# A change to a kernel

A Trainium2 kernel in raw Bass. Each change is traced through the code before it is run; then its result is given, and at the end why.

## The inputs

From the reference program:

~~~python
kernel_name = 'mk_conv_seq_d2_conv_nchw64_4b49e2'
~~~

The reference program's inputs, by name, type and shape:

~~~text
x: float32 [8, 64, 128, 128]
L0_conv_Wq: float32 [64, 64]
L0_conv_bq: float32 [64]
L0_conv_Wk: float32 [64, 64]
L0_conv_bk: float32 [64]
L0_conv_dw0: float32 [64, 1, 5, 1]
L0_conv_bdw0: float32 [64]
L0_conv_pw0: float32 [64, 64]
L0_conv_bpw0: float32 [64]
L0_conv_g0: float32 [64]
L0_conv_be0: float32 [64]
L0_conv_dw1: float32 [64, 1, 1, 5]
L0_conv_bdw1: float32 [64]
L0_conv_pw1: float32 [64, 64]
L0_conv_bpw1: float32 [64]
L0_conv_g1: float32 [64]
L0_conv_be1: float32 [64]
L0_conv_Wh: float32 [64, 128]
L0_conv_bh: float32 [64]
L0_conv_Wo: float32 [64, 64]
L0_conv_bo: float32 [64]
L0_conv_Wp: float32 [64, 64]
L0_conv_bp: float32 [64]
L0_conv_gn: float32 [64]
L0_conv_bn_: float32 [64]
L1_conv_in_proj_w: float32 [256, 64]
L1_conv_conv_w: float32 [128, 4]
L1_conv_conv_b: float32 [128]
L1_conv_x_proj_w: float32 [36, 128]
L1_conv_dt_proj_w: float32 [128, 4]
L1_conv_dt_proj_b: float32 [128]
L1_conv_A_log: float32 [128, 16]
L1_conv_D: float32 [128]
L1_conv_out_proj_w: float32 [64, 128]
L1_conv_proj_w: float32 [64, 64]
L1_conv_proj_b: float32 [64]
L1_conv_ln_g: float32 [64]
L1_conv_ln_b: float32 [64]
~~~

## The kernel

This version passes the check below. Parts that the changes do not touch are left out, as marked.

~~~python
import math
from contextlib import ExitStack
import numpy as np
import concourse.bass as bass
from concourse import mybir
F32 = mybir.dt.float32
BF16 = mybir.dt.bfloat16
ALU = mybir.AluOpType
ACT = mybir.ActivationFunctionType
AX = mybir.AxisListType
LN_EXP = "natural_log_exp_and_others"
P = 128
B, C, H, W = 8, 64, 128, 128
HP, WP = H // 2, W // 2
N = HP * WP
# ... lines 16 to 22 stand in the diff
TAPS = 4
EPS = 1e-5
INV_STD = float(1.0 / np.sqrt(1.0 + 1e-5))
TILES = B * H * W // TB
TPI = TILES // B
PAIRS = TPI // 2
# ... lines 29 to 35 stand in the diff
    ("bpw0", 64, 1), ("g1", 64, 1), ("be1", 64, 1), ("bpw1", 64, 1), ("bo", 128, 64),
    ("gn", 128, 64), ("bn", 128, 64), ("gavg", 64, 64), ("eps", 128, 1),
# ... lines 38 to 45 left out
    _o += _c
NCOL = _o
# ... lines 48 to 54 stand in the diff
        def psum(name):
            return ctx.enter_context(nc.psum_tensor(name, [P, TB], F32))
        def sem(name):
            return ctx.enter_context(nc.semaphore(name))
# ... lines 59 to 64 stand in the diff
        xb = sb("xb", [P, PADH * WP])
# ... lines 66 to 82 stand in the diff
        rden = sb("rden", [P, 4])
# ... lines 84 to 92 left out
        gapf = sb("gapf", [P, 1])
        dwq = sb("dwq", [P, 5])
        woq = sb("woq", [64, 2 * C - 1])
        bov = sb("bov", [P, 2 * C - 1])
        gq = sb("gq", [64, C - 1])
        sbr = sb("sbr", [64, 2])
        pws = sb("pws", [64, 2, 64])
# ... lines 100 to 117 stand in the diff
        pooled = [sem(f"pooled{i}") for i in range(2)]
        tap_v = sem("tap_v")
        tap_x = sem("tap_x")
        tap_h = sem("tap_h")
        setup_v = sem("setup_v")
        setup_p = sem("setup_p")
# ... lines 124 to 133 stand in the diff
        v_mm = sem("v_mm")
# ... lines 135 to 149 stand in the diff
        o_done = sem("o_done")
        zt_mm = sem("zt_mm")
        z_step = sem("z_step")
        var_done = sem("var_done")
        ln_step = sem("ln_step")
# ... lines 155 to 157 left out
        def queries(p, ch, lo=0, hi=P):
            return qlast[p][lo:hi, :] if ch == NQ - 1 else qf[lo:hi, ch * TB:ch * TB + TB]
        block = ctx.enter_context(nc.Block())
# ... lines 161 to 172 stand in the diff
                        for h in range(2):
                            sp.dma_start(xin[s][64 * h:64 * h + 64, :, :].rearrange("p h w -> p (h w)"),
                                         x[b, :, bass.ds((c2 * 2 + s) * 2048, 2048)]).then_inc(x_in[s], 16)
            def store_zn(b, chunks):
                for j in chunks:
                    s = j % 2
                    sp.wait_ge(zn_ready[s], b * (NQ // 2) + j // 2 + 1)
# ... lines 180 to 190 stand in the diff
            for s in range(2):
                sp.wait_ge(zn_out[s], 16 * B * NQ // 2)
            sp.wait_ge(pads_out, 16 * (1 + TAIL // 64))
        @block.gpsimd
        def _(pool):
            pool.memset(zeros[:, :], 0.0).then_inc(zeroed, 1)
            pool.memset(xb[:, :], 0.0).then_inc(zeroed, 1)
# ... lines 198 to 209 stand in the diff
                        pool.wait_ge(x_in[s], (b * 4 + c2 + 1) * 32)
                        pool.wait_ge(pooled[1 - s], (b * 4 + c2 + s) * 2)
                        pool.tensor_tensor(rowsum[:, :, :], xin[s][:, 0:16:2, :], xin[s][:, 1:16:2, :],
                                           ALU.add).then_inc(rows_added, 1)
                        pool.wait_ge(rows_added, (b * 4 + c2) * 2 + s + 1)
                        pool.tensor_tensor(xv[:, bass.ds(2 + c * 8, 8), :], rowsum[0:64, :, 0:W:2],
# ... lines 216 to 221 stand in the diff
                pool.wait_ge(ph_mm, b * NQ)
                pool.wait_ge(setup_v, 4)
# ... lines 224 to 243 stand in the diff
                dve.tensor_scalar(sbr[:, i:i + 1], w(f"g{i}"), INV_STD, None, ALU.mult).then_inc(setup_v, 1)
            dve.wait_ge(setup_v, 4)
# ... lines 246 to 252 left out
            dve.tensor_scalar(bqq[:, 0:1], st[1][:, 0:1], w("bh"), C ** -0.5, ALU.add, ALU.mult).then_inc(setup_v, 1)
            dve.tensor_copy(bov[:, 0:C], w("bo")).then_inc(setup_v, 1)
            dve.wait_ge(setup_p, 3)
# ... lines 256 to 286 stand in the diff
                dve.wait_ge(z_step, g * 9 + 1)
                for qb in range(4):
                    vq = vv[p][:, j * 4 + qb, 0:C]
                    dve.scalar_tensor_tensor(z[:, qb, :], zt[:, qb, 0:C], rden[:, qb:qb + 1], vq,
                                             ALU.mult, ALU.add).then_inc(z_step, 1)
                for qb in range(4):
                    dve.wait_ge(z_step, g * 9 + 2 + qb)
                    dve.bn_stats(stats[:, qb, :], z[:, qb, :]).then_inc(z_step, 1)
                dve.wait_ge(z_step, g * 9 + 9)
# ... lines 296 to 301 stand in the diff
                    dve.tensor_scalar(zn1[:, qb, :], z[:, qb, :], mv[:, qb, 0:1], rstd[:, qb:qb + 1],
                                      ALU.subtract, ALU.mult).then_inc(ln_step, 1)
                dve.wait_ge(ln_step, g * 5 + 4)
# ... lines 305 to 310 left out
            def mean(b):
                for s in range(2):
                    dve.wait_ge(pooled[s], (b + 1) * 8)
                dve.wait_ge(tg_ready, b * 2 * NQ)
                dve.tensor_reduce(gsum[0:64, :], xv[:, 2:2 + HP, :], AX.XY, ALU.add).then_inc(gap_v, 1)
                dve.wait_ge(gap_v, b * 3 + 1)
# ... lines 317 to 398 stand in the diff
                act.copy(osb[:, :], ob[:, :]).then_inc(o_done, 1)
            def rstds(g):
                act.wait_ge(var_done, g * 4 + 4)
# ... lines 402 to 477 stand in the diff
            mm.then_inc(setup_p, 1)
            for i in range(2):
                mm = pe.matmul(st[1][:, 0:1], w(f"whT{i}"), tbr[:, i, 0:1], start=(i == 0), stop=(i == 1))
            mm.then_inc(setup_p, 1)
# ... lines 482 to 535 stand in the diff
                        for half in range(2):
# ... lines 537 to 587 stand in the diff
LAG = 3
# ... lines 589 to 595 left out
def mamba_phase(nc, zn, crow, small, sel, up, out):
    with ExitStack() as ctx:
        def sb(name, shape, dt=F32):
            return ctx.enter_context(nc.sbuf_tensor(name, shape, dt))
        def psum(name):
            return ctx.enter_context(nc.psum_tensor(name, [P, TB], F32))
        def sem(name):
            return ctx.enter_context(nc.semaphore(name))
        skip = AT["gavg"][0] - P
        wt = sb("m_small", [P, NCOL - skip])
        def w(name):
            o, r, c = AT[name]
            return wt[0:r, 0:P] if name == "ident" else wt[0:r, o - skip:o - skip + c]
# ... lines 609 to 654 left out
        small_in = sem("m_small_in")
        pe_passed = sem("m_pe_passed")
        pool_passed = sem("m_pool_passed")
# ... lines 658 to 669 left out
        v_mm = sem("m_v_mm")
# ... lines 671 to 831 left out
            dve.tensor_scalar(neg[:, :], w("ident")[0:64, 0:64], -1.0, None, ALU.mult).then_inc(ini_v, 1)
            dve.tensor_scalar(dskip[:, :], w("ident"), w("Dv"), None, ALU.mult).then_inc(ini_v, 1)
# ... lines 834 to 1025 left out
        def _(pe):
# ... lines 1027 to 1117 left out
            with pe.Fori(0, B) as b:
                with pe.Fori(0, PAIRS) as i:
                    for s in range(2):
# ... lines 1121 to 1124 left out
                        for n in range(K):
# ... lines 1126 to 1135 stand in the diff
    lo = np.floor(pos).astype(np.int32)
    hi = np.minimum(lo + 1, HP - 1)
    f = pos - lo.astype(np.float32)
# ... lines 1139 to 1149 left out
def constants():
    m = upsampling()
    colw = np.concatenate([m.T, m.T], 0)
    up = np.zeros((TPI + 4, P, 4, P), np.float32)
    for t in range(TPI + 4):
        for r, first in enumerate((-1, 0, 0, 1)):
            for half in range(2):
                row = 2 * (t % TPI) + first + half
                if 0 <= row < HP:
                    rows = slice(64 * half, 64 * half + 64)
                    up[t, rows, r] = m[4 * (t % TPI) + r, row] * colw[rows]
    sel = np.zeros((96, S, P), np.float32)
    for part in range(3):
# ... lines 1163 to 1171 stand in the diff
    from concourse.bass_utils import run_bass_kernel_spmd as _run
    a = {n: np.asarray(v) for n, v in inputs.items()}
    l0 = lambda n: a["L0_conv_" + n]
    l1 = lambda n: a["L1_conv_" + n]
# ... lines 1176 to 1182 stand in the diff
    wp_x[63, 0:64] = l0("bp")
    wp_x[63, 64] = 1
    tap = l1("conv_w")
    taps = lambda i, j: np.concatenate([np.broadcast_to(tap[:, i], (64, P)), np.broadcast_to(tap[:, j], (64, P))], 0)
# ... lines 1187 to 1193 stand in the diff
        "dw": np.concatenate([l0("dw0").reshape(64, 5), l0("dw1").reshape(64, 5)], 0),
        "bdw": col(np.concatenate([l0("bdw0"), l0("bdw1")])),
        "bq": twice(col(l0("bq"))), "bk": twice(col(l0("bk"))), "bh": twice(col(l0("bh"))),
# ... lines 1197 to 1204 left out
    small = np.zeros((P, NCOL), np.float32)
    for name, (o, r, c) in AT.items():
# ... lines 1207 to 1213 stand in the diff
    program(nc, *args, out)
    r = _run(nc, [arrays], core_ids=[0])
    return r.results[0]["out"].reshape(B, C, H, W)
~~~

## The check

Each version is built for the chip and then run in the instruction-level simulator with its race detector on. The run must end, and the outputs must be finite and agree with the reference within bounds. A version can fail by a data race, a semaphore race, a deadlock, NaN or inf, wrong values, a read of memory that it has not written, or a refusal by the build. The simulator fills memory that was never written with NaN and refuses most reads of bytes that still belong to an earlier tile.

## Change 1, to the kernel above

~~~diff
--- before.py
+++ after.py
@@ -16,7 +16,12 @@
 TB = 512
 NQ = N // TB
 KT = N // P
-MAX_ROW_T = 20
+S1_PER_PAIR = 3
+S1_FIRST = 8
+ROWS_AT = 12
+ROW_T = 28
+RSTD_T = 20
+ZT_BLOCK = 8
 PADH = HP + 4
 D = 128
 S = 16
@@ -29,7 +34,7 @@
 HEAD = 64
 TAIL = 576
 LAYOUT = [
-    ("ident", 128, 128), ("wqT", 64, 128), ("wkT", 64, 128), ("woT", 64, 64), ("wo", 64, 64), ("wp", 64, 64), ("basis", 64, 63), ("boK", 64, 128),
+    ("ident", 128, 128), ("wqk", 128, 128), ("woT", 64, 64), ("wo", 64, 64), ("wp", 64, 64), ("basis", 64, 63), ("boK", 64, 128),
     ("wpX", 128, 65),
     ("pw0", 64, 64), ("pw1", 64, 64), ("whT0", 64, 128), ("whT1", 64, 128), ("dw", 128, 5),
     ("bdw", 128, 1), ("bq", 128, 1), ("bk", 128, 1), ("bh", 128, 1), ("g0", 64, 1), ("be0", 64, 1),
@@ -48,7 +53,7 @@
 def operand(tile, name):
     o, r, c = AT[name]
     return tile[0:r, o:o + c]
-def attention_phase(nc, x, small, sel, zn):
+def attention_phase(nc, x, small, rows, zn):
     with ExitStack() as ctx:
         def sb(name, shape, dt=F32):
             return ctx.enter_context(nc.sbuf_tensor(name, shape, dt))
@@ -59,6 +64,7 @@
         last = AT["inT"][0]
         wt = sb("a_small", [P, last])
         w = lambda name: operand(wt, name)
+        erow = sb("erow", [P, P], BF16)
         zeros = sb("a_zeros", [P, C])
         xin = [sb(f"xin{i}", [P, 16, W]) for i in range(2)]
         rowsum = sb("rowsum", [P, 8, W])
@@ -66,17 +72,18 @@
         xv = xb[0:64, :].rearrange("p (h w) -> p h w", w=WP)
         xh = xb[64:128, :].rearrange("p (h w) -> p h w", w=WP + 4)
         yc = sb("yc", [P, N])
-        yg = sb("yg", [P, N])
+        yx = sb("yx", [P, TB])
         kt = [sb(f"kt{i}", [P, N]) for i in range(2)]
         qf = sb("qf", [P, N - TB])
         qlast = [sb(f"qlast{i}", [P, TB]) for i in range(2)]
-        ka = sb("ka", [P, N], BF16)
+        ka = [sb(f"ka{i}", [P, N], BF16) for i in range(2)]
         qh = sb("qh", [P, N], BF16)
         qm = sb("qm", [P, N], BF16)
         vv = [sb(f"vv{i}", [P, KT, 2 * C]) for i in range(2)]
         sg = [sb(f"sg{i}", [P, TB]) for i in range(2)]
         kb = sb("kb", [P, TB])
         prob = [sb(f"prob{i}", [P, TB]) for i in range(4)]
+        mneg = [sb(f"mneg{i}", [P, TB], BF16) for i in range(2)]
         mpart = sb("mpart", [P, 32])
         mq = sb("mq", [P, 4])
         osb = sb("osb", [P, TB])
@@ -100,18 +107,16 @@
         tbr = sb("tbr", [64, 2, 2])
         wc = sb("wc", [P, P])
         bqq = sb("bqq", [P, 2])
-        st = [psum(f"st{i}") for i in range(2)]
+        st = [psum(f"st{i}") for i in range(4)]
         s1 = [psum(f"s1{i}") for i in range(2)]
         ob = psum("ob")
-        rb = psum("rb")
-        zb = psum("zb")
-        vb = psum("vb")
-        zt = zb[:, 0:4 * (C + 1)].rearrange("p (q c) -> p q c", c=C + 1)
+        mb = psum("mb")
+        zt = mb[:, 0:4 * (C + 1)].rearrange("p (q c) -> p q c", c=C + 1)
         small_in = sem("a_small_in")
         pads_out = sem("pads_out")
         pe_passed = sem("a_pe_passed")
+        pool_passed = sem("a_pool_passed")
         dve_passed = sem("a_dve_passed")
-        pool_passed = sem("a_pool_passed")
         zeroed = sem("zeroed")
         x_in = [sem(f"x_in{i}") for i in range(2)]
         rows_added = sem("rows_added")
@@ -124,10 +129,9 @@
         setup_a = sem("setup_a")
         gap_v = sem("gap_v")
         tg_ready = sem("tg_ready")
-        q_mm = sem("q_mm")
-        k_mm = sem("k_mm")
+        qk_mm = sem("qk_mm")
         sig_done = sem("sig_done")
-        kb_done = [sem(f"kb_done{i}") for i in range(2)]
+        kb_done = sem("kb_done")
         kf_done = sem("kf_done")
         kh_done = sem("kh_done")
         ka_done = sem("ka_done")
@@ -135,15 +139,15 @@
         v_done = sem("v_done")
         gelu_done = sem("gelu_done")
         ph_mm = sem("ph_mm")
-        qf_done = [sem(f"qf_done{i}") for i in range(2)]
+        qf_done = sem("qf_done")
         qh_done = sem("qh_done")
         qm_done = sem("qm_done")
-        krow = sem("krow")
         s1_mm = sem("s1_mm")
         s1_max = sem("s1_max")
         mq_done = sem("mq_done")
         mrow_mm = sem("mrow_mm")
-        mrow_done = sem("mrow_done")
+        mh_done = sem("mh_done")
+        mneg_done = sem("mneg_done")
         st_mm = sem("st_mm")
         exp_done = sem("exp_done")
         pv_mm = sem("pv_mm")
@@ -161,12 +165,13 @@
         @block.sync
         def _(sp):
             sp.dma_start(wt[:, :], small[:, 0:last]).then_inc(small_in, 16)
+            sp.dma_start(erow[:, :], rows).then_inc(small_in, 16)
             sp.wait_ge(zeroed, 4)
             sp.dma_start(zn[0:HEAD, :], zeros[0:HEAD, :]).then_inc(pads_out, 16)
             for i in range(TAIL // 64):
                 o = HEAD + B * N + 64 * i
                 sp.dma_start(zn[o:o + 64, :], zeros[0:64, :]).then_inc(pads_out, 16)
-            def load_x(b, first):
+            def load_x(b):
                 with sp.Fori(0, 4) as c2:
                     for s in range(2):
                         sp.wait_ge(pooled[s], (b * 4 + c2) * 2)
@@ -180,11 +185,11 @@
                     dst = zn[bass.ds(HEAD + b * N + j * TB, TB), :]
                     sp.dma_start(dst.rearrange("(q p) c -> p q c", p=P),
                                  znb[s][:, :, :]).then_inc(zn_out[s], 16)
-            load_x(0, True)
-            load_x(1, False)
+            load_x(0)
+            load_x(1)
             with sp.Fori(0, B - 2) as b:
                 store_zn(b, range(NQ - 2))
-                load_x(b + 2, False)
+                load_x(b + 2)
                 store_zn(b, range(NQ - 2, NQ))
             for b in (B - 2, B - 1):
                 store_zn(b, range(NQ))
@@ -198,12 +203,7 @@
             for i in range(2):
                 pool.memset(vv[i][:, :, 2 * C - 1:2 * C], 1.0).then_inc(zeroed, 1)
             pool.wait_ge(zeroed, 4)
-            with pool.Fori(0, B) as b:
-                pool.wait_ge(tap_h, b * 5 * NQ)
-                pool.wait_ge(v_mm, b * NQ)
-                pool.wait_ge(tg_ready, b * 2 * NQ)
-                pool.wait_ge(tap_v, b * NQ * 5)
-                pool.sem_inc(pool_passed, 1)
+            def pooling(b):
                 with pool.Fori(0, 4) as c2:
                     for s in range(2):
                         c = c2 * 2 + s
@@ -216,6 +216,7 @@
                                            rowsum[0:64, :, 1:W:2], ALU.add).then_inc(pooled[s], 1)
                         pool.tensor_tensor(xh[:, bass.ds(c * 8, 8), 2:2 + WP], rowsum[64:128, :, 0:W:2],
                                            rowsum[64:128, :, 1:W:2], ALU.add).then_inc(pooled[s], 1)
+            def horizontal(b):
                 pool.wait_ge(pooled[0], (b + 1) * 8)
                 pool.wait_ge(pooled[1], (b + 1) * 8)
                 pool.wait_ge(gelu_done, b * NQ)
@@ -224,20 +225,44 @@
                 for ch in range(NQ):
                     part = slice(ch * TB, ch * TB + TB)
                     yh = yc[64:128, part].rearrange("p (h w) -> p h w", w=WP)
-                    yx = yg[64:128, part].rearrange("p (h w) -> p h w", w=WP)
+                    tx = yx[64:128, :].rearrange("p (h w) -> p h w", w=WP)
                     for k in range(5):
                         tap = dwq[64:128, k:k + 1].unsqueeze(2).broadcast_to([64, 8, WP])
-                        to = yh if k == 0 else yx
-                        if k >= 2:
+                        to = yh if k == 0 else tx
+                        if k >= 1:
                             pool.wait_ge(tap_h, (b * NQ + ch) * 5 + k)
                         pool.tensor_tensor(to, xh[:, ch * 8:ch * 8 + 8, k:k + WP], tap, ALU.mult)\
                             .then_inc(tap_h if k == 0 else tap_x, 1)
                         if k > 0:
                             pool.wait_ge(tap_x, (b * NQ + ch) * 4 + k)
                             pool.tensor_tensor(yh, yh, to, ALU.add).then_inc(tap_h, 1)
+            def rests(b, p):
+                for ch in range(NQ):
+                    cols = slice(ch * TB, ch * TB + TB)
+                    pool.wait_ge(qh_done, b * NQ + ch + 1)
+                    pool.wait_ge(ka_done, b * NQ + ch)
+                    pool.wait_ge(tap_h, (b + 1) * 5 * NQ)
+                    pool.sem_inc(pool_passed, 1)
+                    pool.tensor_tensor(qm[:, cols], queries(p, ch), qh[:, cols], ALU.subtract).then_inc(qm_done, 1)
+                    pool.wait_ge(kh_done, b * NQ + ch + 1)
+                    pool.wait_ge(qm_done, b * NQ + ch + 1)
+                    pool.tensor_tensor(ka[p][64:128, cols], kt[p][64:128, cols], ka[p][64:128, cols],
+                                       ALU.subtract).then_inc(ka_done, 1)
+            with pool.Fori(0, B // 2) as b2:
+                for p in range(2):
+                    b = b2 * 2 + p
+                    pool.wait_ge(tap_h, b * 5 * NQ)
+                    pool.wait_ge(v_mm, b * NQ)
+                    pool.wait_ge(tg_ready, b * 2 * NQ)
+                    pool.wait_ge(tap_v, b * NQ * 5)
+                    pool.wait_ge(ka_done, b * NQ)
+                    pool.sem_inc(pool_passed, 1)
+                    pooling(b)
+                    horizontal(b)
+                    rests(b, p)
         @block.vector
         def _(dve):
-            dve.wait_ge(small_in, 16)
+            dve.wait_ge(small_in, 32)
             dve.tensor_scalar(dwq[:, :], w("dw"), 0.25, None, ALU.mult).then_inc(setup_v, 1)
             dve.tensor_scalar(woq[:, 0:C], w("woT"), 0.25, None, ALU.mult).then_inc(setup_v, 1)
             for i in range(2):
@@ -256,31 +281,34 @@
             dve.tensor_copy(gq[:, :], s1[0][0:64, 0:C - 1]).then_inc(setup_v, 1)
             dve.wait_ge(setup_p, 5)
             dve.tensor_scalar(woq[:, C:2 * C - 1], s1[1][0:64, 0:C - 1], 0.25, None, ALU.mult).then_inc(setup_v, 1)
-            dve.tensor_copy(bov[:, C:2 * C - 1], vb[:, 0:C - 1]).then_inc(setup_v, 1)
-            def vertical(b, ch):
+            dve.tensor_copy(bov[:, C:2 * C - 1], mb[:, 0:C - 1]).then_inc(setup_v, 1)
+            def tap(b, ch, k):
                 yv = yc[0:64, bass.ds(ch * TB, TB)].rearrange("p (h w) -> p h w", w=WP)
-                for k in range(5):
-                    rows = xv[:, bass.ds(ch * 8 + k, 8), :]
-                    if k == 0:
-                        dve.wait_ge(gelu_done, b * NQ)
-                        dve.tensor_scalar(yv, rows, dwq[0:64, 0:1], None, ALU.mult).then_inc(tap_v, 1)
-                    else:
-                        dve.wait_ge(tap_v, (b * NQ + ch) * 5 + k)
-                        dve.scalar_tensor_tensor(yv, rows, dwq[0:64, k:k + 1], yv, ALU.mult,
-                                                 ALU.add).then_inc(tap_v, 1)
-            def maxima(g):
-                for t in range(32):
-                    dve.wait_ge(s1_mm, g * 32 + t + 1)
-                    dve.tensor_reduce(mpart[:, t:t + 1], s1[t % 2][:, :], AX.X, ALU.max).then_inc(s1_max, 1)
-                    if t % 8 == 7:
-                        qb = t // 8
-                        dve.wait_ge(s1_max, g * 32 + t + 1)
-                        if t == 7:
-                            dve.wait_ge(mrow_mm, g)
-                        dve.tensor_reduce(mq[:, qb:qb + 1], mpart[:, t - 7:t + 1], AX.X,
-                                          ALU.max).then_inc(mq_done, 1)
-            def normalise(b, p, j):
-                j2, s = j // 2, j % 2
+                rows_k = xv[:, bass.ds(ch * 8 + k, 8), :]
+                if k == 0:
+                    dve.wait_ge(ph_mm, b * NQ)
+                    dve.tensor_scalar(yv, rows_k, dwq[0:64, 0:1], None, ALU.mult).then_inc(tap_v, 1)
+                else:
+                    dve.wait_ge(tap_v, (b * NQ + ch) * 5 + k)
+                    dve.scalar_tensor_tensor(yv, rows_k, dwq[0:64, k:k + 1], yv, ALU.mult,
+                                             ALU.add).then_inc(tap_v, 1)
+            def maximum(g, t):
+                dve.wait_ge(s1_mm, g * 32 + t + 1)
+                dve.tensor_reduce(mpart[:, t:t + 1], s1[t % 2][:, :], AX.X, ALU.max).then_inc(s1_max, 1)
+                if t % 8 == 7:
+                    qb = t // 8
+                    dve.wait_ge(s1_max, g * 32 + t + 1)
+                    if t == 7:
+                        dve.wait_ge(mrow_mm, g)
+                    dve.tensor_reduce(mq[:, qb:qb + 1], mpart[:, t - 7:t + 1], AX.X,
+                                      ALU.max).then_inc(mq_done, 1)
+            def shift_row(g, par):
+                dve.wait_ge(mh_done, g + 1)
+                for lo in (32, 96):
+                    dve.scalar_tensor_tensor(mneg[par][lo:lo + 32, :], mb[lo:lo + 32, :], -1.0,
+                                             mneg[par][lo:lo + 32, :], ALU.mult,
+                                             ALU.subtract).then_inc(mneg_done, 1)
+            def quotients(b, p, j):
                 g = b * NQ + j
                 dve.wait_ge(zt_mm, g + 1)
                 dve.reciprocal(rden[:, :], zt[:, :, C]).then_inc(z_step, 1)
@@ -296,6 +324,9 @@
                 dve.sem_inc(dve_passed, 1)
                 for qb in range(4):
                     dve.bn_aggr(mv[:, qb, :], stats[:, qb, :]).then_inc(var_done, 1)
+            def normalise(b, j):
+                j2, s = j // 2, j % 2
+                g = b * NQ + j
                 dve.wait_ge(rstd_done, g + 1)
                 dve.wait_ge(var_done, g * 4 + 4)
                 for qb in range(4):
@@ -317,82 +348,79 @@
                 for half in range(2):
                     dve.tensor_scalar(gapf[64 * half:64 * half + 64, :], gsum[0:64, :], 1.0 / (16 * N), None,
                                       ALU.mult).then_inc(gap_v, 1)
-            def keys_queries(b, p):
-                kf = kt[p]
+            def keys_values(b, p, behind):
+                if behind is not None:
+                    for t in range(S1_FIRST):
+                        maximum(behind, t)
                 for ch in range(NQ):
                     g = b * NQ + ch
                     cols = slice(ch * TB, ch * TB + TB)
                     dve.wait_ge(sig_done, g + 1)
-                    dve.wait_ge(k_mm, g + 1)
+                    dve.wait_ge(qk_mm, g * 2 + 2)
                     dve.wait_ge(kf_done, g)
-                    dve.scalar_tensor_tensor(kb[:, :], s1[ch % 2][:, :], w("bk"), sg[ch % 2][:, :], ALU.add,
-                                             ALU.mult).then_inc(kb_done[ch % 2], 1)
-                    dve.wait_ge(kb_done[ch % 2], b * (NQ // 2) + ch // 2 + 1)
-                    dve.tensor_tensor(kf[:, cols], kb[:, :], kf[:, cols], ALU.add).then_inc(kf_done, 1)
+                    dve.scalar_tensor_tensor(kb[:, :], st[2 * (ch % 2) + 1][:, :], w("bk"), sg[ch % 2][:, :],
+                                             ALU.add, ALU.mult).then_inc(kb_done, 1)
+                    dve.wait_ge(kb_done, g + 1)
+                    dve.tensor_tensor(kt[p][:, cols], kb[:, :], kt[p][:, cols], ALU.add).then_inc(kf_done, 1)
+                    if behind is not None:
+                        for t in range(S1_FIRST + 3 * ch, S1_FIRST + 3 * ch + 3):
+                            maximum(behind, t)
                     dve.wait_ge(v_mm, g + 1)
                     dve.tensor_tensor(vv[p][:, ch * 4:ch * 4 + 4, 0:2 * C - 1],
-                                      vb[:, 0:4 * (2 * C - 1)].rearrange("p (t c) -> p t c", c=2 * C - 1),
+                                      mb[:, 0:4 * (2 * C - 1)].rearrange("p (t c) -> p t c", c=2 * C - 1),
                                       bov[:, :].unsqueeze(1).broadcast_to([P, 4, 2 * C - 1]), ALU.add)\
                        .then_inc(v_done, 1)
-                    if ch > 0:
-                        middle(g - 1, p, ch - 1)
-                        query_rest(b, p, ch - 1)
-                middle(b * NQ + NQ - 1, p, NQ - 1)
-                dve.wait_ge(ka_done, (b + 1) * NQ)
-                dve.memset(kf[64:65, :], 1.0).then_inc(krow, 1)
-                query_rest(b, p, NQ - 1)
-            def query_rest(b, p, ch):
-                cols = slice(ch * TB, ch * TB + TB)
-                dve.wait_ge(qh_done, b * NQ + ch + 1)
-                dve.tensor_tensor(qm[:, cols], queries(p, ch), qh[:, cols], ALU.subtract).then_inc(qm_done, 1)
-            def batch(b, p, first, more):
-                maxima(b * NQ + 1)
-                if not first:
-                    normalise(b - 1, 1 - p, NQ - 1)
-                taps = {1: (0, 1), 2: (2, 3), 3: (4, 5), 4: (6,), 5: (7,)}
-                for j in range(NQ - 2):
-                    maxima(b * NQ + j + 2)
-                    normalise(b, p, j)
-                    if more and j == 0:
-                        mean(b + 1)
-                    if more:
-                        for ch in taps.get(j, ()):
-                            vertical(b + 1, ch)
-                if more:
-                    keys_queries(b + 1, 1 - p)
-                    maxima(b * NQ + NQ)
-                normalise(b, p, NQ - 2)
-            def middle(g, p, ch):
-                cols = slice(ch * TB, ch * TB + TB)
-                dve.wait_ge(kh_done, g + 1)
-                dve.tensor_tensor(ka[64:128, cols], kt[p][64:128, cols], ka[64:128, cols],
-                                  ALU.subtract).then_inc(ka_done, 1)
+            def chunk(b, p, j, first, more):
+                g = b * NQ + j
+                before = not (first and j == 0)
+                pb, pp, pj = (b, p, j - 1) if j > 0 else (b - 1, 1 - p, NQ - 1)
+                deferred = more and j == NQ - 2
+                if deferred or (not more and j == NQ - 1):
+                    quotients(pb, pp, pj)
+                    if deferred:
+                        for ch in TAPS_AT.get(j, ()):
+                            for k in range(5):
+                                tap(b + 1, ch, k)
+                    normalise(pb, pj)
+                    if deferred:
+                        keys_values(b + 1, 1 - p, g + 1)
+                        shift_row(g + 1, (j + 1) % 2)
+                    return
+                todo = [(ch, k) for ch in TAPS_AT.get(j, ()) for k in range(5)] if more else []
+                for t in range(32):
+                    maximum(g + 1, t)
+                    if t == ZT_BLOCK and before:
+                        quotients(pb, pp, pj)
+                    if t > ZT_BLOCK and t % 2 == 0 and todo:
+                        tap(b + 1, *todo.pop(0))
+                if before:
+                    normalise(pb, pj)
+                shift_row(g + 1, (j + 1) % 2)
+                if more and j == 1:
+                    mean(b + 1)
+            def image(b, p, first, more):
+                for j in range(NQ):
+                    chunk(b, p, j, first, more)
             mean(0)
             with dve.Fori(0, NQ) as ch:
-                vertical(0, ch)
-            keys_queries(0, 0)
-            maxima(0)
-            batch(0, 0, True, True)
+                for k in range(5):
+                    tap(0, ch, k)
+            keys_values(0, 0, None)
+            for t in range(32):
+                maximum(0, t)
+            shift_row(0, 0)
+            image(0, 0, True, True)
             with dve.Fori(0, (B - 2) // 2) as b2:
                 for s in range(2):
-                    batch(b2 * 2 + s + 1, 1 - s, False, True)
-            batch(B - 1, 1, False, False)
-            normalise(B - 1, 1, NQ - 1)
+                    image(b2 * 2 + s + 1, 1 - s, False, True)
+            image(B - 1, 1, False, False)
+            quotients(B - 1, 1, NQ - 1)
+            normalise(B - 1, NQ - 1)
         @block.scalar
         def _(act):
-            def exps(g, next_row, rest, at=MAX_ROW_T):
-                for t in range(KT):
-                    if t == at and next_row is not None:
-                        max_row(g + 1, next_row)
-                    if t == KT - 6 and rest:
-                        rstds(g - 1)
-                    act.wait_ge(st_mm, g * KT + t + 1)
-                    if t >= 4:
-                        act.wait_ge(pv_mm, g * (KT // 2) + (t - 4) // 2 + 1)
-                    act.activation(prob[t % 4][:, :], st[t % 2][:, :], ACT.Exp).then_inc(exp_done, 1)
-            def max_row(g, row):
+            def shift(g, par):
                 act.wait_ge(mrow_mm, g + 1)
-                act.mul(row, rb[0:1, :], -1.0).then_inc(mrow_done, 1)
+                act.mul(mneg[par][:, :], mb[:, :], -1.0).then_inc(mh_done, 1)
             def outputs(g):
                 act.wait_ge(pv_mm, (g + 1) * (KT // 2))
                 act.wait_ge(zt_mm, g)
@@ -402,76 +430,77 @@
                 act.activation(lnv[:, :], mv[:, :, 1], ACT.Ln, bias=w("eps")).then_inc(setup_a, 1)
                 act.wait_ge(setup_a, g + 1)
                 act.activation(rstd[:, :], lnv[:, :], ACT.Exp, scale=-0.5).then_inc(rstd_done, 1)
-            def keys(b, p, ch):
-                g = b * NQ + ch
-                act.wait_ge(q_mm, g + 1)
-                act.wait_ge(kb_done[ch % 2], b * (NQ // 2) + ch // 2)
-                act.activation(sg[ch % 2][:, :], st[ch % 2][:, :], ACT.Sigmoid, bias=w("bq")).then_inc(sig_done, 1)
-                if ch > 0:
-                    round_keys(b, p, ch - 1)
+            def scaled(p, ch, half):
+                cols, rows_c, tops = slice(ch * TB, ch * TB + TB), slice(ch * 8, ch * 8 + 8), slice(ch * 8 + 2, ch * 8 + 10)
+                lo = 64 * half
+                src = xv[:, tops, :] if half == 0 else xh[:, rows_c, 2:2 + WP]
+                act.activation(kt[p][lo:lo + 64, cols].rearrange("p (h w) -> p h w", w=WP), src, ACT.Copy,
+                               scale=gapf[lo:lo + 64, :]).then_inc(tg_ready, 1)
             def round_keys(b, p, ch):
                 act.wait_ge(kf_done, b * NQ + ch + 1)
-                act.copy(ka[:, ch * TB:ch * TB + TB], kt[p][:, ch * TB:ch * TB + TB]).then_inc(kh_done, 1)
-            def scaled(p, ch):
-                cols, rows, tops = bass.ds(ch * TB, TB), bass.ds(ch * 8, 8), bass.ds(ch * 8 + 2, 8)
-                act.activation(kt[p][0:64, cols].rearrange("p (h w) -> p h w", w=WP), xv[:, tops, :], ACT.Copy,
-                               scale=gapf[0:64, :]).then_inc(tg_ready, 1)
-                act.activation(kt[p][64:128, cols].rearrange("p (h w) -> p h w", w=WP), xh[:, rows, 2:2 + WP],
-                               ACT.Copy, scale=gapf[64:128, :]).then_inc(tg_ready, 1)
+                act.copy(ka[p][:, ch * TB:ch * TB + TB], kt[p][:, ch * TB:ch * TB + TB]).then_inc(kh_done, 1)
             def keys_queries(b, p):
                 act.wait_ge(tap_v, (b + 1) * NQ * 5)
                 act.wait_ge(tap_h, (b + 1) * 5 * NQ)
                 act.wait_ge(setup_v, 14)
+                for half in range(4):
+                    cols = slice(half * 2 * TB, half * 2 * TB + 2 * TB)
+                    act.activation(yc[:, cols], yc[:, cols], ACT.Gelu, bias=w("bdw")).then_inc(gelu_done, 2)
                 for ch in range(NQ):
+                    g = b * NQ + ch
+                    act.wait_ge(qk_mm, g * 2 + 1)
+                    act.wait_ge(kb_done, g - 1) if ch > 0 else act.wait_ge(kb_done, g)
+                    act.activation(sg[ch % 2][:, :], st[2 * (ch % 2)][:, :], ACT.Sigmoid, bias=w("bq"))\
+                       .then_inc(sig_done, 1)
+                    if ch > 0:
+                        round_keys(b, p, ch - 1)
                     cols = slice(ch * TB, ch * TB + TB)
-                    act.activation(yg[:, cols], yc[:, cols], ACT.Gelu, bias=w("bdw")).then_inc(gelu_done, 1)
-                for ch in range(NQ):
-                    keys(b, p, ch)
-                    cols = slice(ch * TB, ch * TB + TB)
-                    act.wait_ge(ph_mm, b * NQ + ch + 1)
-                    act.activation(queries(p, ch), ob[:, :], ACT.Identity, bias=bqq[:, 0:1])\
-                       .then_inc(qf_done[ch % 2], 1)
-                    act.wait_ge(qf_done[ch % 2], b * (NQ // 2) + ch // 2 + 1)
+                    act.wait_ge(ph_mm, g + 1)
+                    act.activation(queries(p, ch), ob[:, :], ACT.Identity, bias=bqq[:, 0:1]).then_inc(qf_done, 1)
+                    act.wait_ge(qf_done, g + 1)
                     act.copy(qh[:, cols], queries(p, ch)).then_inc(qh_done, 1)
                 round_keys(b, p, NQ - 1)
                 act.preload_act_table_set(LN_EXP)
-            def batch(b, p, first, more):
-                g = b * NQ
-                exps(g, qf[64:65, TB:2 * TB], not first)
+            def chunk(b, p, j, first, more):
+                g = b * NQ + j
+                deferred = more and j == NQ - 2
+                if more and j == 2:
+                    act.wait_ge(gap_v, (b + 1) * 3 + 3)
+                for t in range(KT):
+                    if t == RSTD_T and not (first and j == 0):
+                        rstds(g - 1)
+                    if t == ROW_T and not deferred and (more or j < NQ - 1):
+                        shift(g + 1, (j + 1) % 2)
+                    if more and 2 <= j < NQ - 2 and t in (8, 12, 16, 22):
+                        n = (8, 12, 16, 22).index(t)
+                        scaled(1 - p, 2 * (j - 2) + n // 2, n % 2)
+                    act.wait_ge(st_mm, g * KT + t + 1)
+                    if t >= 4:
+                        act.wait_ge(pv_mm, g * (KT // 2) + (t - 4) // 2 + 1)
+                    act.activation(prob[t % 4][:, :], st[t % 4][:, :], ACT.Exp).then_inc(exp_done, 1)
                 outputs(g)
-                exps(g + 1, qf[64:65, 2 * TB:3 * TB], True)
-                outputs(g + 1)
-                if more:
-                    act.wait_ge(gap_v, (b + 1) * 3 + 3)
-                with act.Fori(2, NQ - 2) as j:
-                    exps(b * NQ + j, qf[64:65, bass.ds((j + 1) * TB, TB)], True)
-                    outputs(b * NQ + j)
-                    if more:
-                        for half in range(2):
-                            scaled(1 - p, j * 2 + (half - 4))
-                exps(g + NQ - 2, qlast[p][64:65, :], True)
-                outputs(g + NQ - 2)
-                if more:
+                if deferred:
                     keys_queries(b + 1, 1 - p)
-                    act.wait_ge(qm_done, (b + 2) * NQ)
-                exps(g + NQ - 1, qf[64:65, 0:TB] if more else None, True)
-                outputs(g + NQ - 1)
-            act.wait_ge(small_in, 16)
+                    shift(g + 1, (j + 1) % 2)
+            def image(b, p, first, more):
+                for j in range(NQ):
+                    chunk(b, p, j, first, more)
+            act.wait_ge(small_in, 32)
             act.wait_ge(gap_v, 3)
             for ch in range(NQ):
-                scaled(0, ch)
+                for half in range(2):
+                    scaled(0, ch, half)
             keys_queries(0, 0)
-            act.wait_ge(qm_done, NQ)
-            max_row(0, qf[64:65, 0:TB])
-            batch(0, 0, True, True)
+            shift(0, 0)
+            image(0, 0, True, True)
             with act.Fori(0, (B - 2) // 2) as b2:
                 for s in range(2):
-                    batch(b2 * 2 + s + 1, 1 - s, False, True)
-            batch(B - 1, 1, False, False)
+                    image(b2 * 2 + s + 1, 1 - s, False, True)
+            image(B - 1, 1, False, False)
             rstds(B * NQ - 1)
         @block.tensor
         def _(pe):
-            pe.wait_ge(small_in, 16)
+            pe.wait_ge(small_in, 32)
             pe.wait_ge(setup_v, 8)
             for i in range(2):
                 mm = pe.matmul(st[0][64 * i:64 * i + 64, 0:P], pws[:, i, :], w(f"whT{i}"), start=True, stop=True)
@@ -482,54 +511,111 @@
             pe.matmul(s1[0][0:64, 0:C - 1], w("wp"), w("basis"), start=True, stop=True).then_inc(setup_p, 1)
             pe.wait_ge(setup_v, 12)
             pe.matmul(s1[1][0:64, 0:C - 1], w("wo"), gq[:, :], start=True, stop=True).then_inc(setup_p, 1)
-            pe.matmul(vb[:, 0:C - 1], w("boK"), gq[:, :], start=True, stop=True).then_inc(setup_p, 1)
+            pe.matmul(mb[:, 0:C - 1], w("boK"), gq[:, :], start=True, stop=True).then_inc(setup_p, 1)
             pe.wait_ge(setup_v, 14)
-            def score_block(t, q0):
+            def score_block(g, p, j, t):
+                pe.wait_ge(s1_max, g * 32 + t - 1) if t >= 2 else pe.wait_ge(s1_max, g * 32)
                 qb, kc = t // 8, t % 8
-                q = bass.ds(q0 + qb * P, P)
-                keys = ka[:, kc * TB:kc * TB + TB]
+                q = slice(j * TB + qb * P, j * TB + qb * P + P)
+                keys = ka[p][:, kc * TB:kc * TB + TB]
                 pe.matmul(s1[t % 2][:, :], qh[:, q], keys, start=True, stop=False)
                 pe.matmul(s1[t % 2][:, :], qm[:, q], keys, start=False, stop=True).then_inc(s1_mm, 1)
-            def maxima_blocks(g, q0, t):
-                pe.wait_ge(s1_max, g * 32 + t - 1) if t >= 2 else pe.wait_ge(s1_max, g * 32)
-                score_block(t, q0)
             def max_rows(g):
                 pe.wait_ge(mq_done, g * 4 + 4)
-                pe.wait_ge(mrow_done, g)
+                pe.wait_ge(z_step, (g - 1) * 9) if not isinstance(g, int) else \
+                    pe.wait_ge(z_step, max(g - 1, 0) * 9)
+                pe.wait_ge(mneg_done, g * 2)
                 for qb in range(4):
-                    mm = pe.matmul(rb[0:1, qb * P:qb * P + P], mq[:, qb:qb + 1], w("ident"),
+                    mm = pe.matmul(mb[:, qb * P:qb * P + P], mq[:, qb:qb + 1].broadcast_to([P, P]), w("ident"),
                                    start=True, stop=True)
                 mm.then_inc(mrow_mm, 1)
             def project(g):
                 pe.wait_ge(o_done, g + 1)
-                pe.wait_ge(ln_step, g * 5)
                 for qb in range(4):
                     mm = pe.matmul(zt[:, qb, :], osb[:, qb * P:qb * P + P], w("wpX"), start=True, stop=True)
                 mm.then_inc(zt_mm, 1)
-            def chunk(g, p, q, ahead, behind, fresh=None):
-                pe.wait_ge(mrow_done, g + 1)
-                if fresh is not None:
-                    pe.wait_ge(sig_done, fresh * NQ + NQ)
-                for t in range(KT + 2):
-                    if t < KT:
-                        if t >= 2:
-                            pe.wait_ge(exp_done, g * KT + t - 1)
-                        pe.matmul(st[t % 2][:, :], kt[p][0:C + 1, t * P:t * P + P], q,
-                                  start=True, stop=True).then_inc(st_mm, 1)
-                    if fresh is not None and t == 1:
-                        pe.wait_ge(qm_done, fresh * NQ + NQ)
-                        pe.wait_ge(krow, fresh + 1)
-                        pe.wait_ge(v_done, fresh * NQ + NQ)
-                    first = 0 if fresh is None else 2
-                    if ahead is not None and first <= t < KT // 2 + first:
-                        for u in (2 * (t - first), 2 * (t - first) + 1):
-                            maxima_blocks(g + 1, ahead, u)
-                    if ahead is not None and t == MAX_ROW_T - 2:
+            def keys_queries(b, p, behind, pq):
+                if behind is not None:
+                    for t in range(S1_FIRST):
+                        score_block(behind, pq, NQ - 1, t)
+                for ch in range(NQ):
+                    g = b * NQ + ch
+                    cols = slice(ch * TB, ch * TB + TB)
+                    pe.wait_ge(tg_ready, g * 2 + 2)
+                    pe.wait_ge(kb_done, g - 1 if ch > 0 else g)
+                    if ch < 2 and behind is not None:
+                        pe.wait_ge(exp_done, behind * KT)
+                    pe.sem_inc(pe_passed, 1)
+                    for half in range(2):
+                        lo = 64 * half
+                        pe.matmul(st[2 * (ch % 2) + half][:, :], w("wqk")[lo:lo + 64, :], kt[p][lo:lo + 64, cols],
+                                  start=True, stop=True).then_inc(qk_mm, 1)
+                    if behind is not None:
+                        for t in range(S1_FIRST + 3 * ch, S1_FIRST + 3 * ch + 3):
+                            score_block(behind, pq, NQ - 1, t)
+                    pe.wait_ge(v_done, g)
+                    if ch == 0 and behind is not None:
+                        pe.wait_ge(z_step, (behind - 1) * 9)
+                    pe.sem_inc(pe_passed, 1)
+                    for t in range(4):
+                        o = 2 * WP + (ch * 4 + t) * P
+                        mm = pe.matmul(mb[:, t * (2 * C - 1):(t + 1) * (2 * C - 1)], xb[0:64, o:o + P], woq[:, :],
+                                       start=True, stop=True)
+                    mm.then_inc(v_mm, 1)
+                    pe.wait_ge(gelu_done, g + 1)
+                    if ch == 0:
+                        if behind is not None:
+                            pe.wait_ge(o_done, behind)
+                    else:
+                        pe.wait_ge(qf_done, g)
+                    pe.matmul(ob[:, :], wc[:, :], yc[:, ch * TB:ch * TB + TB], start=True,
+                              stop=True).then_inc(ph_mm, 1)
+                if behind is not None:
+                    pe.wait_ge(v_done, b * NQ + NQ)
+                    max_rows(behind)
+            def chunk(b, p, j, first, more):
+                g = b * NQ + j
+                par = j % 2
+                deferred = more and j == NQ - 2
+                fresh = more and j == NQ - 1
+                ahead = not deferred and (more or j < NQ - 1)
+                blocks = 0
+                pe.wait_ge(mneg_done, g * 2 + 2)
+                if fresh or (first and j == 0):
+                    pe.wait_ge(qf_done, (b + 1 if fresh else b) * NQ + NQ)
+                    pe.wait_ge(kb_done, (b + 1 if fresh else b) * NQ + NQ)
+                    pe.wait_ge(kf_done, (b + 1 if fresh else b) * NQ + NQ)
+                    pe.wait_ge(v_done, (b + 1 if fresh else b) * NQ + NQ)
+                for i in range(KT // 2 + 1):
+                    if i < KT // 2:
+                        if i >= 2:
+                            pe.wait_ge(exp_done, g * KT + 2 * i - 2)
+                        elif not (first and j == 0):
+                            pe.wait_ge(exp_done, g * KT + 2 * i - 2)
+                        pe.sem_inc(pe_passed, 1)
+                        banks = [st[(2 * i + half) % 4] for half in range(2)]
+                        for half in range(2):
+                            lo = 64 * half
+                            pe.matmul(banks[half][:, :], erow[lo:lo + 64, :], mneg[par][lo:lo + 64, :],
+                                      start=True, stop=False)
+                        for half in range(2):
+                            lo, t = 64 * half, 2 * i + half
+                            pe.matmul(banks[half][:, :], kt[p][lo:lo + 64, t * P:t * P + P],
+                                      queries(p, j, lo, lo + 64), start=False, stop=True).then_inc(st_mm, 1)
+                    if ahead:
+                        if fresh and i == 1:
+                            pe.wait_ge(qm_done, (b + 2) * NQ)
+                            pe.wait_ge(ka_done, (b + 2) * NQ)
+                        if not (fresh and i == 0):
+                            for _ in range(min(S1_PER_PAIR, 32 - blocks)):
+                                score_block(g + 1, 1 - p if fresh else p, 0 if fresh else j + 1, blocks)
+                                blocks += 1
+                    if i == 1 and not (first and j == 0):
+                        project(g - 1)
+                    if ahead and i == ROWS_AT:
                         max_rows(g + 1)
-                    if behind and t == 3:
-                        project(g - 1)
-                    if t >= 3 and t % 2 == 1:
-                        k = t - 3
+                    if i >= 1:
+                        k = 2 * (i - 1)
                         if k == 0:
                             pe.wait_ge(o_done, g)
                         pe.wait_ge(exp_done, g * KT + k + 2)
@@ -537,51 +623,25 @@
                             mm = pe.matmul(ob[64 * half:64 * half + 64, :], vv[p][:, k + half, C:2 * C],
                                            prob[(k + half) % 4][:, :], start=(k == 0), stop=(k == KT - 2))
                         mm.then_inc(pv_mm, 1)
-            def keys_queries(b, p, behind):
-                for ch in range(NQ):
-                    g = b * NQ + ch
-                    cols = slice(ch * TB, ch * TB + TB)
-                    pe.wait_ge(tg_ready, (b * NQ + ch + 1) * 2)
-                    pe.wait_ge(kb_done[ch % 2], b * (NQ // 2) + ch // 2)
-                    pe.sem_inc(pe_passed, 1)
-                    pe.matmul(st[ch % 2][:, :], w("wqT"), kt[p][0:64, cols], start=True, stop=True).then_inc(q_mm, 1)
-                    pe.matmul(s1[ch % 2][:, :], w("wkT"), kt[p][0:64, cols], start=True, stop=True).then_inc(k_mm, 1)
-                    pe.wait_ge(v_done, g)
-                    pe.sem_inc(pe_passed, 1)
-                    for t in range(4):
-                        o = 2 * WP + (ch * 4 + t) * P
-                        mm = pe.matmul(vb[:, t * (2 * C - 1):(t + 1) * (2 * C - 1)], xb[0:64, o:o + P], woq[:, :],
-                                       start=True, stop=True)
-                    mm.then_inc(v_mm, 1)
-                    pe.wait_ge(gelu_done, b * NQ + ch + 1)
-                    if ch == 0:
-                        if behind:
-                            pe.wait_ge(o_done, b * NQ - 1)
-                    else:
-                        pe.wait_ge(qf_done[(ch - 1) % 2], b * (NQ // 2) + (ch - 1) // 2 + 1)
-                    pe.matmul(ob[:, :], wc[:, :], yg[:, ch * TB:ch * TB + TB], start=True,
-                              stop=True).then_inc(ph_mm, 1)
-            def batch(b, p, first, more):
-                g = b * NQ
-                chunk(g, p, qf[0:C + 1, 0:TB], TB, not first)
-                with pe.Fori(1, NQ - 1) as j:
-                    chunk(b * NQ + j, p, qf[0:C + 1, bass.ds(j * TB, TB)], j * TB + TB, True)
-                if more:
-                    keys_queries(b + 1, 1 - p, True)
-                chunk(g + NQ - 1, p, qlast[p][0:C + 1, :], 0 if more else None, True, b + 1 if more else None)
-            keys_queries(0, 0, False)
+                if deferred:
+                    keys_queries(b + 1, 1 - p, g + 1, p)
+            def image(b, p, first, more):
+                for j in range(NQ):
+                    chunk(b, p, j, first, more)
+            keys_queries(0, 0, None, None)
             pe.wait_ge(qm_done, NQ)
-            pe.wait_ge(krow, 1)
+            pe.wait_ge(ka_done, NQ)
+            for t in range(32):
+                score_block(0, 0, 0, t)
             pe.wait_ge(v_done, NQ)
-            for t in range(32):
-                maxima_blocks(0, 0, t)
             max_rows(0)
-            batch(0, 0, True, True)
+            image(0, 0, True, True)
             with pe.Fori(0, (B - 2) // 2) as b2:
                 for s in range(2):
-                    batch(b2 * 2 + s + 1, 1 - s, False, True)
-            batch(B - 1, 1, False, False)
+                    image(b2 * 2 + s + 1, 1 - s, False, True)
+            image(B - 1, 1, False, False)
             project(B * NQ - 1)
+TAPS_AT = {2: (0, 1), 3: (2, 3), 4: (4, 5), 5: (6,), 6: (7,)}
 K = 13
 LEAD = 4
 AHEAD = 3
@@ -1126,10 +1186,10 @@
                             step(n, g + 1, 1 - s, False)
                             prep(n, g + 2, s, b * PAIRS + i + 2)
                             post(n, g)
-def program(nc, x, small, sel, up, out):
+def program(nc, x, small, sel, up, rows, out):
     zn = nc.dram_tensor("zn_tokens", (HEAD + B * N + TAIL, C), F32, kind="Internal").ap()
     crow = nc.dram_tensor("c_rows", (2, (S + NB) * TB), F32, kind="Internal").ap()
-    attention_phase(nc, x, small, sel, zn)
+    attention_phase(nc, x, small, rows, zn)
     mamba_phase(nc, zn, crow, small, sel, up, out)
 def upsampling():
     pos = np.arange(2 * HP, dtype=np.float32) * np.float32((HP - 1) / (2 * HP - 1))
@@ -1163,9 +1223,11 @@
         for n in range(S):
             sel[32 * part + n, n, :] = 1
     eye = np.eye(P, dtype=np.float32)
+    rows = np.zeros((P, P), np.float32)
+    rows[0::32] = 1
     return {"ident": eye,
             "gavg": np.full((64, 64), 1 / 64, np.float32), "cent": eye[:64, :64] - np.float32(1 / 64),
-            "eps": np.full((P, 1), EPS, np.float32)}, sel.reshape(96, -1), up.reshape(-1, 4 * P)
+            "eps": np.full((P, 1), EPS, np.float32)}, sel.reshape(96, -1), up.reshape(-1, 4 * P), rows
 def kernel(**inputs):
     import ml_dtypes
     import concourse.bacc as _bacc
@@ -1176,7 +1238,7 @@
     col = lambda v: v.reshape(-1, 1)
     twice = lambda v: np.concatenate([v, v], 0)
     over = lambda v: np.broadcast_to(v.reshape(1, -1), (P, v.size))
-    ops, sel, up = constants()
+    ops, sel, up, rows = constants()
     basis = centred_basis()
     wp_x = np.zeros((64, 65), np.float32)
     wp_x[0:63, 0:64] = basis.T
@@ -1187,7 +1249,7 @@
     xp = l1("x_proj_w")
     gap = np.zeros((P, 16), np.float32)
     ops.update({
-        "wqT": np.concatenate([l0("Wq").T] * 2, 1), "wkT": np.concatenate([l0("Wk").T] * 2, 1),
+        "wqk": np.concatenate([np.concatenate([l0("Wq").T] * 2, 1), np.concatenate([l0("Wk").T] * 2, 1)], 0),
         "woT": l0("Wo").T, "wo": l0("Wo"), "wp": l0("Wp"), "basis": basis,
         "boK": np.broadcast_to(col(l0("bo")), (64, P)), "wpX": twice(wp_x), "pw0": l0("pw0"), "pw1": l0("pw1"),
         "whT0": np.concatenate([l0("Wh")[:, :64].T] * 2, 1), "whT1": np.concatenate([l0("Wh")[:, 64:].T] * 2, 1),
@@ -1207,7 +1269,7 @@
         small[0:r, o:o + c] = ops[name]
     nc = _bacc.Bacc("TRN2", target_bir_lowering=False, num_devices=1)
     arrays = {"x": np.ascontiguousarray(a["x"]).reshape(B, C, H * W), "small": small,
-              "sel": sel.astype(ml_dtypes.bfloat16), "up": up}
+              "sel": sel.astype(ml_dtypes.bfloat16), "up": up, "rows": rows.astype(ml_dtypes.bfloat16)}
     args = [nc.dram_tensor(n, v.shape, mybir.dt.from_np(v.dtype), kind="ExternalInput").ap()
             for n, v in arrays.items()]
     out = nc.dram_tensor("out", (B, C, H * W), F32, kind="ExternalOutput").ap()
~~~

### Trace

1. The hunks, in order.
 - Constants: S1_PER_PAIR 3, S1_FIRST 8, ROWS_AT 12, ROW_T 28, RSTD_T 20, ZT_BLOCK 8. LAYOUT: "wqk" replaces "wqT" and "wkT".
 - SBUF: `erow`, `yx`, a second `ka` and two `mneg` come in; `yg` goes.
 - PSUM: four `st`, two `s1`, `ob`, `mb`; `rb`, `zb`, `vb` merge into `mb`.
 - Semaphores: `qk_mm`, `mh_done`, `mneg_done` are new; `kb_done` and `qf_done` become single; `q_mm`, `k_mm`, `krow` and `mrow_done` go.
 - SP: loads `erow`, and `small_in` reaches 32.
 - Pool: loop split into pooling, horizontal, rests; it takes over the `qm` and `ka` residues.
 - DVE, ACT, PE: chunks are rewritten and unrolled per image, the row maximum enters by a bf16 matmul, and keys and queries run after chunk 6.
 - Host: `rows` input, with ones at rows 0, 32, 64, 96.

2. Space and names. PSUM is 4+2+1+1 = 8 banks, all there are. SBUF per partition: yg −16384, yx +2048, ka +8192, mneg +2048, erow +256, wt −512, so it shrinks. Argument order x, small, sel, up, rows matches `program(nc, x, small, sel, up, rows, out)`. `erow` is written whole by DMA; DVE, ACT and PE all wait for 32, which only both DMAs together can reach.

3. Is the shift right? `mq[:, qb:qb+1].broadcast_to([P, P])` against ident gives mq[j] in every row of `mb`. `act.mul(mneg, mb, -1.0)` rounds −m to bf16; `shift_row` on rows 32–63 and 96–127 makes (−m) − hi. The erow half at lo picks rows lo and lo+32, so hi+lo is added. Other rows are finite and multiplied by zero. The remaining error is constant per query and cancels in the quotient. The DVE instruction has one PSUM input and starts at quadrants 1 and 3, which is legal.

4. Row tiles. Each half does K=64 at partitions 0 or 64, into `st[(2i+half)%4]`. Could two row tiles meet in one bank? Half 0 always takes st[0] or st[2], half 1 st[1] or st[3]; `keys_queries` uses `st[2*(ch%2)+half]`, the same parity. The two open groups lie in different banks, so neither `start=True` clears the other.

5. `st` reuse. i=0 waits exp_done g*32−2, so t=28,29 of the last chunk are read; i=1 waits g*32; i=2 waits g*32+2; i=16 issues no scores. In keys_queries, ch 0 and 1 wait exp_done behind*32, all exps through chunk 6. ch=2 waits kb_done g−1, so ch 0 has been read by DVE, and that instruction waited on sig_done. Chunk 7 waits kb_done for all eight. Ordered.

6. After setup, `mb` has three users. max_rows(g+1) in chunk g waits z_step g*9 (zt of g−1 consumed; project(g−1) was at i=1) and mneg_done (g+1)*2. project(g) in chunk g+1 follows that chunk's wait `mneg_done, g*2 + 2`, so the shift has been read by both ACT and DVE. At the seam, v matmuls wait z_step (behind−1)*9 and v_done; max_rows(behind) waits all v_done. The final `project(B * NQ - 1)` lost its `ln_step` wait: does anything order it after quotients(62)? ACT runs rstds(62) at t=20 of chunk 63, which waits var_done 252, before outputs(63) raises o_done to 64. That closes it.

7. `mneg[par]` for g+1 was last read in chunk g−1. `shift` waits mrow_mm g+2, raised by max_rows(g+1) in chunk g; the Trainium skill states that matmuls complete in program order, so the reads are over.

8. Seam liveness, b=0, g=6, behind=7. PE scores 0–7, DVE takes maxima 0–7. PE qk ch0, ACT gelu then sigmoid ch0, DVE kb and kf, maxima 8–10; PE block 10 needs s1_max 224+9, maximum 8, which follows kf. Next come v, ph, qf, qh. ch=7 does blocks 29–31, since 8+24 = 32. ACT sigmoid ch waits kb_done g−1, already reached. Then max_rows, shift, shift_row. No cycle is found.

9. Is old qh/qm column 7 overwritten early? ACT writes qh ch 7 after ph_mm of ch 7, which PE issues after block 31. Pool writes qm 7 after qh_done. `ka` now has two copies, so next-image keys do not meet blocks still reading `ka[p]`. `qf` 0–6 are free after chunk 6; chunk 7 uses `qlast[p]`. The next rewrite of `qf` follows PE's qm_done and ka_done waits in chunk 7, and ACT trails PE by st_mm.

10. Ordinary chunk. Blocks: 3 per i, 32 done at i=10 (i=11 when fresh), max_rows at i=12. DVE reaches quotients after maximum 8; PE issues project at i=1 before block 6, with no wait on DVE beyond s1_max. ACT t=20 waits var_done, given by quotients; DVE normalise waits rstd; shift at t=28 waits max_rows at i=12, and st for t=28 comes later. Live.

11. Taps: ten instructions at even t from 10 to 30 gives eleven places. Chunk 7's taps run in the deferred branch before keys_values, and ACT's tap_v wait then holds. `yc` is rewritten only after ph_mm b*NQ on both DVE and Pool, and gelu in place precedes ph. `gelu_done` rises by 2 per 1024 columns, four times, 8 per image; ch=0 needs 1, ch=2 needs 3. The architecture overview in the Trainium skill says compute semaphores go by 1, and the programming model says they can; whether the builder refuses 2 is not shown, so this remains a small risk.

12. Pool's single `yx`: k=1 waits tap_h 5x+1, which counts the previous k=4 add; k≥2 waits 5x+k; each add waits tap_x. Cross-instruction hazards are covered. rests waits kh_done and qh_done, and touches no PSUM. pooling(b+1) waits tap_v, tap_h, v_mm, tg_ready and ka_done of image b, so `xb` readers are done.

13. scaled: j=2..5, n 0–3 gives chunks 0–7 and both halves, 16 tg_ready. gapf is awaited by gap_v (b+1)*3+3 at j=2, and mean ran at j=1. SP's load_x(b+2) depends on Pool only, whose waits are met within image b, so chunks 6 and 7 still get stored.

14. Weighing: no fault found. The riskiest accesses are the shared `mb` bank, closed by `pe.wait_ge(mneg_done, g * 2 + 2)` and the z_step wait in max_rows; left are the increment by 2 and lines not printed. The forecast is a pass.

Verdict before the run: it passes the check (chance of passing: 83 in 100).

### Result

The version passed the check. It also gave the right result on a Trainium2 chip.

## Why change 1 passed

A near version deadlocked:

~~~text
DeadlockException: Deadlock detected!
simulate(): machine quiescent with 15 timeline(s) still parked — deadlock:
  Core 0: PE waits for DVE, DVE waits for PE.
  The program has branches, so an instruction said to be still to come may never run.
  Core 0: PE is stuck at I-14434 (Matmult, kernel.py:521): s1_max (Sem133) is 232 and must be >= 233. DVE I-2254 (TensorReduce, kernel.py:297) would add 1, but comes 1 instruction after I-2252, where DVE is stuck; 791 more instructions would add to it.
  Core 0: DVE is stuck at I-2252 (TensorTensor, kernel.py
~~~

From that version to this one:

~~~diff
--- before.py
+++ after.py
@@ -363,4 +363,7 @@
                     dve.wait_ge(kb_done, g + 1)
                     dve.tensor_tensor(kt[p][:, cols], kb[:, :], kt[p][:, cols], ALU.add).then_inc(kf_done, 1)
+                    if behind is not None:
+                        for t in range(S1_FIRST + 3 * ch, S1_FIRST + 3 * ch + 3):
+                            maximum(behind, t)
                     dve.wait_ge(v_mm, g + 1)
                     dve.tensor_tensor(vv[p][:, ch * 4:ch * 4 + 4, 0:2 * C - 1],
@@ -368,7 +371,4 @@
                                       bov[:, :].unsqueeze(1).broadcast_to([P, 4, 2 * C - 1]), ALU.add)\
                        .then_inc(v_done, 1)
-                    if behind is not None:
-                        for t in range(S1_FIRST + 3 * ch, S1_FIRST + 3 * ch + 3):
-                            maximum(behind, t)
             def chunk(b, p, j, first, more):
                 g = b * NQ + j
@@ -532,5 +532,4 @@
             def project(g):
                 pe.wait_ge(o_done, g + 1)
-                pe.wait_ge(mneg_done, g * 2 + 4)
                 for qb in range(4):
                     mm = pe.matmul(zt[:, qb, :], osb[:, qb * P:qb * P + P], w("wpX"), start=True, stop=True)
~~~

The tightest place is the first seam, in `keys_queries`/`keys_values` with `behind` = 7. There are only two `s1` banks, so a score block from t=2 on waits for `s1_max, g * 32 + t - 1`.

After `S1_FIRST` = 8 maxima, `s1_max` is 224 + 8 = 232. Blocks 8 and 9 need 231 and 232 and can issue; block 10 needs 233, which is maximum 8. On the PE queue, ch 0's value matmuls stand after block 10.

Here DVE takes maxima 8–10 after the `kf_done` increment and before `dve.wait_ge(v_mm, g + 1)`, so block 10 is released and the value matmuls follow.

The near version put those maxima after the value add. Its message shows PE at 232, needing 233, and DVE stuck at a TensorTensor that waits for PE. The message is cut off, but it puts the TensorReduce that would release PE one instruction after the stuck TensorTensor, and in that version's order the instruction just before that maximum is the value add, which waits on `v_mm`.

That version also had `pe.wait_ge(mneg_done, g * 2 + 4)` in `project`. For `project(B * NQ - 1)` it asks for 130, while 64 calls of `shift_row` give 128. By the code that would hang too (not run; the first deadlock hid it). Inside `chunk` the entry wait already gives the same value.

The deciding rule comes from the code: semaphore counts and each queue's order.

The trace in hindsight. Step 8 decided it: it placed maxima 8–10 before the value matmuls and gave block 10's need as 224+9.

Step 10, "with no wait on DVE beyond s1_max", is false: every chunk opens with `pe.wait_ge(mneg_done, g * 2 + 2)`, which DVE raises, and a fresh chunk also waits on `kb_done`, `kf_done` and `v_done`. Liveness still holds.

Step 11 credits the architecture overview with "compute semaphores go by 1"; that stands in the Trainium skill's page on kernel development and optimization.

Step 14 ranked `mb` riskiest, whereas the near version's run broke at step 8's seam.

The pass settles the doubt about the increment by 2: it builds, and the result was right on a chip. The doubt about unprinted lines closes for this version.

To carry over. When blocks through a two-bank PSUM ring are interleaved with other work on two in-order queues, write both queues side by side at the seam and check that each ring release comes before any wait on work the producer queues behind the blocked block. Check a per-chunk wait's target at the last call against the total number of increments.
